# A change to a kernel

A Trainium2 kernel in raw Bass. Each change is traced through the code before it is run; then its result is given, and at the end why.

## The inputs

From the reference program:

~~~python
kernel_name = 'mk_seq_preln_d1_jaxref_r8_41d28f'
_drawn_inputs = setup_inputs
def setup_inputs(seed: int=0):
    np.random.seed(seed)
    _w = jnp.asarray
    def _L0_attn_setup():
        import jax, jax.numpy as jnp
        import numpy as np
        EMBED_DIM = 128
        NUM_HEADS = 8
        NUM_POINTS = 4
        B, N = (4, 1024)
        key = jax.random.key(seed)
        ks = jax.random.split(key, 8)
        C, H, P = (EMBED_DIM, NUM_HEADS, NUM_POINTS)
        sc = 1.0 / np.sqrt(C)
        x = jax.random.normal(ks[0], (B, N, C), dtype=jnp.float32)
        W_off = jax.random.normal(ks[1], (C, H * P * 2), dtype=jnp.float32) * sc
        b_off = jax.random.normal(ks[2], (H * P * 2,), dtype=jnp.float32) * 0.1
        W_attn = jax.random.normal(ks[3], (C, H * P), dtype=jnp.float32) * sc
        b_attn = jax.random.normal(ks[4], (H * P,), dtype=jnp.float32) * 0.1
        W_out = jax.random.normal(ks[5], (C, C), dtype=jnp.float32) * sc
        b_out = jax.random.normal(ks[6], (C,), dtype=jnp.float32) * 0.1
        return {'x': x, 'W_off': W_off, 'b_off': b_off, 'W_attn': W_attn, 'b_attn': b_attn, 'W_out': W_out, 'b_out': b_out}
    _L0_attn_in = _L0_attn_setup()
    def _L0_ffn_setup():
        import jax, jax.numpy as jnp
        import numpy as np
        B, S, D, M, E, K = (2, 256, 128, 176, 8, 2)
        key = jax.random.key(seed)
        k0, k1, k2, k3, k4 = jax.random.split(key, 5)
        scale = 0.02
        return {'x': jax.random.normal(k0, (B, S, D), dtype=jnp.float32), 'w_gate': jax.random.normal(k1, (D, E), dtype=jnp.float32) * scale, 'w_g': jax.random.normal(k2, (E, D, M), dtype=jnp.float32) * scale, 'w_u': jax.random.normal(k3, (E, D, M), dtype=jnp.float32) * scale, 'w_d': jax.random.normal(k4, (E, M, D), dtype=jnp.float32) * scale}
    _L0_ffn_in = _L0_ffn_setup()
    _d = {'L0_attn_x': _L0_attn_in['x'], 'L0_attn_W_off': _L0_attn_in['W_off'], 'L0_attn_b_off': _L0_attn_in['b_off'], 'L0_attn_W_attn': _L0_attn_in['W_attn'], 'L0_attn_b_attn': _L0_attn_in['b_attn'], 'L0_attn_W_out': _L0_attn_in['W_out'], 'L0_attn_b_out': _L0_attn_in['b_out'], 'L0_ffn_w_gate': _L0_ffn_in['w_gate'], 'L0_ffn_w_g': _L0_ffn_in['w_g'], 'L0_ffn_w_u': _L0_ffn_in['w_u'], 'L0_ffn_w_d': _L0_ffn_in['w_d']}
    _x0 = _d['L0_attn_x']
    _d['L0_attn_x'] = jax.random.normal(jax.random.fold_in(jax.random.key(seed), 1), (4, 512, 128), dtype=_x0.dtype)
    del _x0
    return _d
def setup_inputs(seed=0):
    import zlib
    import numpy as np
    out = dict(_drawn_inputs(seed))
    spreads = {}
    factors = {'L0_attn_b_attn': 4.986,
     'L0_attn_b_out': 5.002,
     'L0_ffn_w_gate': 8.0,
     'L0_ffn_w_g': 8.0,
     'L0_ffn_w_u': 8.0,
     'L0_ffn_w_d': 8.0}
    for name, (base, spread) in spreads.items():
        noise = np.random.default_rng([zlib.crc32(name.encode()), seed]).standard_normal(out[name].shape)
        drawn = base * np.exp(spread * noise) if base else spread * noise
        out[name] = jnp.asarray(drawn.astype(out[name].dtype))
    for name, factor in factors.items():
        out[name] = (out[name] * factor).astype(out[name].dtype)
    return out
~~~

## The kernel

This version passes the check below. Parts that the changes do not touch are left out, as marked.

~~~python
import concourse.bass as bass
from concourse import mybir
from contextlib import ExitStack
def deform_attn_then_moe(nc, x, w_off, b_off, w_attn, b_attn, w_out, b_out, w_gate, w_g, w_u, w_d, out):
    fp32, fp32r, bf16, i32 = (mybir.dt.float32, mybir.dt.float32r, mybir.dt.bfloat16, mybir.dt.int32)
    ALU = mybir.AluOpType
    ACT = mybir.ActivationFunctionType
    AX = mybir.AxisListType
    B, N, C = x.shape
    P = 128
    T = N // P
    NE, _, FM = w_g.shape
    HALL = NE * FM
    M = HALL // P
    HP = w_attn.shape[1]
    NP = 4
    NHD = HP // NP
    LO, HI = 16, C // 16
    JL = P // LO
    QL = HP // JL
    PIECES = 3
    GK = 2 * NE
    EPS = 1e-5
    LOWEST = -3.0e38
    LAG = 3
    NH = 3
    NS = 4
# ... lines 28 to 31 left out
    with ctx:
        def sb(name, shape, dt=fp32):
            return ctx.enter_context(nc.sbuf_tensor(name, shape, dt))
        def sem(name):
            return ctx.enter_context(nc.semaphore(name))
# ... lines 37 to 46 left out
        wgt = sb("wgt", [P, NE])
        wgt2 = sb("wgt2", [P, 2, NE], fp32r)
# ... lines 49 to 56 left out
        col = sb("col", [P, 4])
        row_n = sb("row_n", [P, HP], i32)
        seat = sb("seat", [HP, QL * JL, LO], bf16)
# ... lines 60 to 65 left out
        spread = sb("spread", [GK, HALL], fp32r)
# ... lines 67 to 94 left out
        loT = sb("loT", [HP, N], bf16)
        rep = sb("rep", [P, QL, N], bf16)
# ... lines 97 to 107 left out
        xlo = sb("xlo", [P, 2, N], fp32r)
        sc = sb("sc", [P, T, NE])
        top = sb("top", [P, T, 8])
        tkey = sb("tkey", [P, T, 8])
        kgt = sb("kgt", [P, T, NE])
        keq = sb("keq", [P, T, NE])
        key = sb("key", [P, T, NE])
        one1 = sb("one1", [P, T, NE])
        both = sb("both", [P, T, NE])
        sign = sb("sign", [P, T, NE])
        gap = sb("gap", [P, T])
        th = sb("th", [P, T])
        gs = sb("gs", [P, T, NE])
        g2 = sb("g2", [P, T, 2, NE], fp32r)
        gT = sb("gT", [GK, 2, N], fp32r)
        sg = sb("sg", [P, 2, N])
        su = sb("su", [P, 2, N])
        hh = sb("hh", [P, NH, N])
        hhi = sb("hhi", [P, NS, N], fp32r)
        hlo = sb("hlo", [P, NS, N], fp32r)
        gw = sb("gw", [P, 2, N])
        ys = sb("ys", [P, N])
        def bank(name):
            return ctx.enter_context(nc.psum_tensor(name, [P, 512], fp32))
        ps_g = [bank("ps_g0"), bank("ps_g1")]
        ps_u = [bank("ps_u0"), bank("ps_u1")]
        ps_w, ps_y = bank("ps_w"), bank("ps_y")
        ps_s = [bank("ps_s0"), bank("ps_s1")]
        ld_x = [sem(f"ld_x{b}") for b in range(B)]
        ld_p, ld_wo, ld_bo, ld_wgt = map(sem, ["ld_p", "ld_wo", "ld_bo", "ld_wgt"])
        ld_w = [sem(f"ld_w{i}") for i in range(3)]
        st_out = sem("st_out")
        pool_c, ident_ok, identb_ok, sel_ok, seat_ok, spread_ok, wcat_ok, whi_ok, wlo_ok, cwp_ok, cw_ok, wgt_ok = map(
            sem, ["pool_c", "ident_ok", "identb_ok", "sel_ok", "seat_ok", "spread_ok", "wcat_ok", "whi_ok", "wlo_ok",
                  "cwp_ok", "cw_ok", "wgt_ok"])
        dve, pool = sem("dve"), sem("pool")
        (var_ok, rs_ok, nb_ok, pr_ok, sub_ok, exp_ok, tv_ok, tp_ok, tr_ok, tbd_ok, lo_ok, wt_ok) = map(sem, [
            "var_ok", "rs_ok", "nb_ok", "pr_ok", "sub_ok", "exp_ok", "tv_ok", "tp_ok", "tr_ok", "tbd_ok", "lo_ok", "wt_ok"])
        (hi_ok, xn_ok, xnp_ok, xnT_ok, prp_ok, xb_ok, eqh_ok, aw_ok, oh_ok, look_ok, ss_ok) = map(sem, [
            "hi_ok", "xn_ok", "xnp_ok", "xnT_ok", "prp_ok", "xb_ok", "eqh_ok", "aw_ok", "oh_ok", "look_ok", "ss_ok"])
        lop_ok, loT_ok = sem("lop_ok"), sem("loT_ok")
        repp_ok, rep_ok = sem("repp_ok"), sem("rep_ok")
        (varb_ok, rsb_ok, xn2_ok, xn2p_ok, xhi_ok, xlo_ok, scp_ok, sc_ok, gap_ok, th_ok, g2_ok, gTp_ok,
         gT_ok, y_ok, yp_ok, out_ok) = map(sem, [
             "varb_ok", "rsb_ok", "xn2_ok", "xn2p_ok", "xhi_ok", "xlo_ok", "scp_ok", "sc_ok", "gap_ok",
             "th_ok", "g2_ok", "gTp_ok", "gT_ok", "y_ok", "yp_ok", "out_ok"])
        (pg_ok, pu_ok, pw_ok, gw_ok, sg_ok, su_ok, hh_ok, hhi_ok, hlo_ok, dn_ok) = map(sem, [
            "pg_ok", "pu_ok", "pw_ok", "gw_ok", "sg_ok", "su_ok", "hh_ok", "hhi_ok", "hlo_ok", "dn_ok"])
        TURNS = [(0, 1), (1, 2), (2, B)]
        PR_AT = {0: (ps_u[0], 0), 1: (ps_u[1], 0), 2: (ps_y, 0), 3: (ps_y, 256)}
        def turn(b):
            return next(i for i, (b0, b1) in enumerate(TURNS) if b < b1)
        def tiles(b0, b1):
            return slice(b0 * T, b1 * T)
        block = ctx.enter_context(nc.Block())
        @block.sync
        def _(sp):
            xv = x.rearrange("b (t p) c -> b p t c", p=P)
            sp.dma_start(xs[:, 0:T, :], xv[0]).then_inc(ld_x[0], 16)
            sp.dma_start(wp[:, 0:2 * HP], w_off).then_inc(ld_p, 16)
            sp.dma_start(wp[:, 2 * HP:3 * HP], w_attn).then_inc(ld_p, 16)
            for b in range(1, B):
                sp.dma_start(xs[:, b * T:(b + 1) * T, :], xv[b]).then_inc(ld_x[b], 16)
            sp.dma_start(raw[:, 0, :].rearrange("p (e m) -> p e m", e=NE), w_g_v).then_inc(ld_w[0], 16)
            sp.dma_start(raw[:, 1, :].rearrange("p (e m) -> p e m", e=NE), w_u_v).then_inc(ld_w[1], 16)
            sp.dma_start(raw[:, 2, :].rearrange("p (c d) -> p c d", c=M), w_d_v).then_inc(ld_w[2], 16)
            ov = out.rearrange("b (t p) c -> b p t c", p=P)
# ... lines 175 to 179 left out
        def _(eng):
# ... lines 181 to 188 left out
            eng.iota(part[:, :], pattern=[[0, 1]], base=0, channel_multiplier=1).then_inc(pool_c, 1)
            eng.iota(row_n[:, :], pattern=[[1, HP]], base=0, channel_multiplier=0).then_inc(pool_c, 1)
            eng.iota(row_hi_i[:, :, :], pattern=[[1, HI], [0, JL]], base=0, channel_multiplier=0).then_inc(pool_c, 1)
            eng.iota(rank_i[:, :], pattern=[[-1, NE]], base=NE, channel_multiplier=0).then_inc(pool_c, 1)
            eng.memset(ones[:, :], 1.0).then_inc(pool_c, 1)
            link(eng.memset(mhalf[:, :], -0.5))
# ... lines 195 to 209 left out
            def weigh_hi(b):
                eng.wait_ge(eqh_ok, b + 1)
                eng.wait_ge(wt_ok, turn(b) + 1)
                if b >= 1:
                    eng.wait_ge(ss_ok, b)
                eng.tensor_tensor(aw[:, :, :, :], eqh[:, :, :, :],
                                  wt[:, tiles(b, b + 1), :].rearrange("p t (q j) -> p (t q) j", j=JL)
                                  .unsqueeze(2).to_broadcast([P, T * QL, HI, JL]), ALU.mult).then_inc(aw_ok, 1)
            rstd(ve, mv, rs, tiles(0, 1), var_ok, 1, rs_ok)
            residual(0)
# ... lines 220 to 245 left out
        def _(act):
            act.dma_start(bp[:, 0:2 * HP], b_off.partition_broadcast(P)).then_inc(ld_p, 16)
            act.dma_start(bp[:, 2 * HP:3 * HP], b_attn.partition_broadcast(P)).then_inc(ld_p, 16)
            act.dma_start(bo[:, :], b_out.partition_broadcast(P)).then_inc(ld_bo, 16)
            act.dma_start(wgt[:, :], w_gate).then_inc(ld_wgt, 16)
            act.dma_start(wo[:, :], w_out).then_inc(ld_wo, 16)
            A = nc.scalar.activation
            def channels(b):
                act.wait_ge(xnp_ok, b + 1)
                A(xnT[:, b, :], ps_g[b % 2][:, :], ACT.Copy).then_inc(xnT_ok, 1)
            def norm1(b):
                act.wait_ge(nb_ok, 1)
                act.wait_ge(xnp_ok, b - 1)
                for t in range(b * T, (b + 1) * T):
                    A(xn[:, t % (2 * T), :], xs[:, t, :], ACT.Identity, bias=nb[:, t:t + 1], scale=rs[:, t:t + 1]
                      ).then_inc(xn_ok, 1)
            def exps(i):
                t = tiles(*TURNS[i])
                act.wait_ge(sub_ok, i + 1)
                A(ex[:, t, :, :], ex[:, t, :, :], ACT.Exp).then_inc(exp_ok, 1)
            def weights_hi(i):
                act.wait_ge(ld_w[i], 16)
                A(whi[:, i, :], raw[:, i, :], ACT.Copy).then_inc(whi_ok, 1)
            def low_T(b):
                act.wait_ge(lop_ok, b + 1)
                if b >= 1:
                    act.wait_ge(repp_ok, QL * b)
                A(loT[:, :], ps_s[1][0:HP, 0:256].bitcast(bf16), ACT.Copy).then_inc(loT_ok, 1)
            def digits(b, q0, q1):
                for q in range(q0, q1):
                    act.wait_ge(repp_ok, b * QL + q + 1)
                    if b >= 1 and q == 0:
                        act.wait_ge(oh_ok, b)
                    A(rep[:, q, :], ps_s[q % 2][:, :], ACT.Copy).then_inc(rep_ok, 1)
            def x_hi(b):
                act.wait_ge(xn2p_ok, b + 1)
                if b >= 2:
                    act.wait_ge(pu_ok, M * (b - 1))
                A(xhi[:, b % 2, :], ps_s[0][:, :], ACT.Copy).then_inc(xhi_ok, 1)
            def split(b):
                act.wait_ge(gap_ok, b + 1)
                A(th[:, :], gap[:, :], ACT.Tanh, scale=0.5).then_inc(th_ok, 1)
            def gates_T(b):
                act.wait_ge(gTp_ok, b + 1)
                if b >= 2:
                    act.wait_ge(pw_ok, M * (b - 1))
                A(gT[:, b % 2, :], ps_s[1][0:GK, :], ACT.Copy).then_inc(gT_ok, 1)
            channels(0)
            weights_hi(0)
            channels(1)
            exps(0)
            low_T(0)
            digits(0, 0, QL)
            weights_hi(1)
            norm1(2)
            exps(1)
            low_T(1)
            channels(2)
            norm1(3)
            digits(1, 0, QL)
            channels(3)
            x_hi(0)
            weights_hi(2)
            exps(2)
            act.wait_ge(ident_ok, 1)
            A(warm[:, :], ident[:, 0:1], ACT.Silu)
            split(0)
            def high(j):
                act.wait_ge(hh_ok, j + 1)
                if j >= NS:
                    act.wait_ge(dn_ok, j - NS + 1)
                A(hhi[:, j % NS, :], hh[:, j % NH, :], ACT.Copy).then_inc(hhi_ok, 1)
            def y_out(b):
                act.wait_ge(dn_ok, M * (b + 1))
                if b >= 1:
                    act.wait_ge(yp_ok, b)
                A(ys[:, :], ps_y[:, :], ACT.Copy).then_inc(y_ok, 1)
            def gate(j):
                act.wait_ge(pw_ok, j + 1)
                if j >= 2:
                    act.wait_ge(hh_ok, j - 1)
                A(gw[:, j % 2, :], ps_w[:, :], ACT.Copy).then_inc(gw_ok, 1)
            for b in range(B):
                for m in range(M):
                    k = b * M + m
                    act.wait_ge(pg_ok, k + 1)
                    if k >= 2:
                        act.wait_ge(su_ok, k - 1)
                    A(sg[:, k % 2, :], ps_g[k % 2][:, :], ACT.Silu).then_inc(sg_ok, 1)
                    if k == 1:
                        gates_T(0)
                        gate(0)
                    if k >= 1:
                        gate(k)
                        high(k - 1)
                    if m == 2 and b >= 1:
                        y_out(b - 1)
                    if b + 1 < B:
                        if m == 6:
                            x_hi(b + 1)
                        if m == 8:
                            split(b + 1)
# ... lines 348 to 359 left out
        def _(eng):
            n = [0]
            V = nc.vector
            def did(ins):
                n[0] += 1
                ins.then_inc(dve, 1)
                return n[0]
            def after(step):
                eng.wait_ge(dve, step)
            def link(ins):
                after(did(ins))
# ... lines 371 to 383 left out
            def neg_bias(t):
                eng.wait_ge(rs_ok, 3)
                V.scalar_tensor_tensor(out=nb[:, t], in0=mv[:, t, 0], scalar=-1.0, in1=rs[:, t],
                                       op0=ALU.mult, op1=ALU.mult).then_inc(nb_ok, 1)
            def norm1(b):
                eng.wait_ge(rs_ok, turn(b) + 1)
                if b >= 2:
                    eng.wait_ge(xnp_ok, b - 1)
                normalise(xn, xs, mv, rs, b, xn_ok)
            def norm2(b):
                eng.wait_ge(rsb_ok, b + 1)
                if b >= 1:
                    eng.wait_ge(xn2p_ok, b)
                normalise(xn2, x2, mvb, rsb, b, xn2_ok)
            def project(i):
                b0, b1 = TURNS[i]
                eng.wait_ge(prp_ok, b1)
                u, o = PR_AT[b0]
                nt = (b1 - b0) * T
                V.tensor_tensor(pr[:, tiles(b0, b1), :],
                                u[:, o:o + nt * 2 * HP].rearrange("p (t n) -> p t n", t=nt),
                                bcat[:, :].unsqueeze(1).to_broadcast([P, nt, 2 * HP]), ALU.add).then_inc(pr_ok, 1)
                eng.wait_ge(pr_ok, i + 1)
            step = {}
            def clamp(i):
                t = tiles(*TURNS[i])
                step["cc"] = did(V.tensor_scalar(cc[:, t, :], pr[:, t, 0:HP], C - 1.0, -float(C), ALU.min, ALU.max))
            def magnitude(i):
                t = tiles(*TURNS[i])
                after(step["cc"])
                step["ia"] = did(V.scalar_tensor_tensor(out=ia[:, t, :], in0=cc[:, t, :], scalar=-1.0,
                                                        in1=cc[:, t, :], op0=ALU.mult, op1=ALU.max))
            def to_int(i):
                t = tiles(*TURNS[i])
                after(step["ia"])
                step["ii"] = did(V.tensor_copy(ii[:, t, :], ia[:, t, :]))
                step["ng"] = did(V.tensor_scalar(ng[:, t, :], cc[:, t, :], -1.0, -float(C), ALU.is_le, ALU.mult))
            def rounded_up(i):
                t = tiles(*TURNS[i])
                after(step["ii"])
                step["ig"] = did(V.tensor_tensor(ig[:, t, :], ii[:, t, :], ia[:, t, :], ALU.is_gt))
            def wrap_by(i):
                t = tiles(*TURNS[i])
                after(step["ng"])
                step["fl"] = did(V.tensor_tensor(fl[:, t, :], ii[:, t, :], ng[:, t, :], ALU.add))
            def wrap(i):
                t = tiles(*TURNS[i])
                after(step["fl"])
                step["cc"] = did(V.tensor_tensor(cc[:, t, :], fl[:, t, :], ig[:, t, :], ALU.subtract))
            def index(i):
                t = tiles(*TURNS[i])
                after(step["cc"])
                step["ix"] = did(V.scalar_tensor_tensor(out=ix[:, t, :], in0=cc[:, t, :], scalar=-1.0,
                                                        in1=cc[:, t, :], op0=ALU.mult, op1=ALU.max))
            def high_digit(i):
                t = tiles(*TURNS[i])
                after(step["ix"])
                step["ih"] = did(V.tensor_scalar(ih[:, t, :], ix[:, t, :], 4, None, ALU.arith_shift_right))
            def both_digits(i):
                t = tiles(*TURNS[i])
                after(step["ih"])
                V.scalar_tensor_tensor(out=lo[:, t, :], in0=ih[:, t, :], scalar=-float(LO), in1=ix[:, t, :],
                                       op0=ALU.mult, op1=ALU.add).then_inc(lo_ok, 1)
                V.tensor_copy(hi[:, t, :], ih[:, t, :]).then_inc(hi_ok, 1)
            def logits(t):
                return pr[:, t, HP:2 * HP].rearrange("p t (h q) -> p t h q", q=NP)
            def points_max(i):
                t = tiles(*TURNS[i])
                step["mx"] = did(V.tensor_reduce(mx[:, t, :], logits(t), AX.X, ALU.max))
            def points_sub(i):
                t = tiles(*TURNS[i])
                after(step["mx"])
                nt = t.stop - t.start
                V.tensor_tensor(ex[:, t, :, :], logits(t), mx[:, t, :].unsqueeze(3).to_broadcast([P, nt, NHD, NP]),
                                ALU.subtract).then_inc(sub_ok, 1)
            def points_sum(i):
                t = tiles(*TURNS[i])
                eng.wait_ge(exp_ok, i + 1)
                step["sm"] = did(V.tensor_reduce(sm[:, t, :], ex[:, t, :, :], AX.X, ALU.add))
            def points_inv(i):
                t = tiles(*TURNS[i])
                after(step["sm"])
                step["sm"] = did(V.reciprocal(sm[:, t, :], sm[:, t, :]))
            def points_out(i):
                t = tiles(*TURNS[i])
                after(step["sm"])
                nt = t.stop - t.start
                V.tensor_tensor(wt[:, t, :].rearrange("p t (h q) -> p t h q", q=NP), ex[:, t, :, :],
                                sm[:, t, :].unsqueeze(3).to_broadcast([P, nt, NHD, NP]), ALU.mult
                                ).then_inc(wt_ok, 1)
            def table_in(i):
                b0, b1 = TURNS[i]
                eng.wait_ge(xnT_ok, b1)
                V.tensor_tensor(tv[:, b0:b1, :], own[:, :].unsqueeze(1).to_broadcast([P, b1 - b0, HI]),
                                xnT[:, b0:b1, 0:1].to_broadcast([P, b1 - b0, HI]), ALU.mult).then_inc(tv_ok, 1)
            def table_got(i):
                b0, b1 = TURNS[i]
                eng.wait_ge(tp_ok, i + 1)
                V.tensor_copy(tr[:, b0:b1, 0, :], ps_w[:, b0 * HI:b1 * HI].rearrange("p (b a) -> p b a", a=HI)
                              ).then_inc(tr_ok, 1)
            def table_1(i):
                b0, b1 = TURNS[i]
                eng.wait_ge(tr_ok, i + 1)
                step["t1"] = did(V.tensor_copy(t3[:, b0:b1, 0, :], tr[:, b0:b1, 0, :]))
            def table_rest(i):
                b0, b1 = TURNS[i]
                after(step["t1"])
                step["tr1"] = did(V.tensor_tensor(tr[:, b0:b1, 1, :], tr[:, b0:b1, 0, :], t3[:, b0:b1, 0, :],
                                                  ALU.subtract))
            def table_2(i):
                b0, b1 = TURNS[i]
                after(step["tr1"])
                step["t2"] = did(V.tensor_copy(t3[:, b0:b1, 1, :], tr[:, b0:b1, 1, :]))
            def table_3(i):
                b0, b1 = TURNS[i]
                after(step["t2"])
                step["t3"] = did(V.tensor_tensor(t3[:, b0:b1, 2, :], tr[:, b0:b1, 1, :], t3[:, b0:b1, 1, :],
                                                 ALU.subtract))
            def table_out(i):
                b0, b1 = TURNS[i]
                after(step["t3"])
                k = (b1 - b0) * PIECES
                V.tensor_tensor(tbd[:, b0:b1, :, :, :].rearrange("p b k a j -> p (b k) a j"),
                                own[:, :].unsqueeze(1).unsqueeze(1).to_broadcast([P, k, HI, JL]),
                                t3[:, b0:b1, :, :].rearrange("p b k a -> p (b k) a").unsqueeze(3)
                                .to_broadcast([P, k, HI, JL]), ALU.mult).then_inc(tbd_ok, 1)
            def hi_onehot(b):
                eng.wait_ge(hi_ok, turn(b) + 1)
                if b >= 1:
                    eng.wait_ge(aw_ok, b)
                V.tensor_tensor(eqh[:, :, :, :], row_hi[:, :, :].unsqueeze(1).to_broadcast([P, T * QL, HI, JL]),
                                hi[:, tiles(b, b + 1), :].rearrange("p t (q j) -> p (t q) j", j=JL)
                                .unsqueeze(2).to_broadcast([P, T * QL, HI, JL]), ALU.is_equal).then_inc(eqh_ok, 1)
            def lo_onehot(b):
                eng.wait_ge(rep_ok, QL * (b + 1))
                if b >= 1:
                    eng.wait_ge(look_ok, b * T // 2)
                V.tensor_scalar(oh[:, :, :], rep[:, :, :], col[:, 0:1], None, ALU.is_equal).then_inc(oh_ok, 1)
            def attend(b):
                eng.wait_ge(aw_ok, b + 1)
                w = QL * HI * JL
                for t in range(T):
                    if t % 2 == 0:
                        eng.wait_ge(look_ok, b * T // 2 + t // 2 + 1)
                    ins = V.tensor_tensor_reduce(junk[:, t, :], aw[:, t * QL:(t + 1) * QL, :, :]
                                                 .rearrange("p q a j -> p (q a j)"),
                                                 ps_s[t // 2][:, t % 2 * w:(t % 2 + 1) * w], 1.0, 0.0,
                                                 ALU.mult, ALU.add, ss[:, b * T + t:b * T + t + 1])
                ins.then_inc(ss_ok, 1)
            def add_attention(b):
                eng.wait_ge(ss_ok, b + 1)
                eng.wait_ge(xb_ok, b + 1)
                for u in range(b * T, (b + 1) * T):
                    ins = did(V.scalar_tensor_tensor(out=x2[:, u, :], in0=cw[:, :], scalar=ss[:, u:u + 1],
                                                     in1=xb[:, u, :], op0=ALU.mult, op1=ALU.add))
                step["x2"] = ins
            def stats2(b):
                after(step["x2"])
                stats(x2, st6b, mvb, b * T, (b + 1) * T).then_inc(varb_ok, 1)
            def x_lo(b):
                eng.wait_ge(xhi_ok, b + 1)
                if b >= 2:
                    eng.wait_ge(pu_ok, M * (b - 1))
                V.tensor_tensor(xlo[:, b % 2, :], ps_s[0][:, :], xhi[:, b % 2, :].bitcast(fp32), ALU.subtract
                                ).then_inc(xlo_ok, 1)
            def wide(v):
                return v.unsqueeze(2).to_broadcast([P, T, NE])
            def best(b):
                eng.wait_ge(scp_ok, b + 1)
                V.tensor_reduce(sc[:, :, :], ps_s[1][:, 0:T * 2 * NE].rearrange("p (t k e) -> p t e k", t=T, k=2),
                                AX.X, ALU.add).then_inc(sc_ok, 1)
                eng.wait_ge(sc_ok, b + 1)
                for t in range(T):
                    ins = V.max(top[:, t, :], sc[:, t, :])
                link(ins)
                V.tensor_tensor(gap[:, :], top[:, :, 0], top[:, :, 1], ALU.subtract).then_inc(gap_ok, 1)
                s1 = did(V.tensor_tensor(keq[:, :, :], sc[:, :, :], wide(top[:, :, 1]), ALU.is_equal))
                did(V.tensor_tensor(kgt[:, :, :], sc[:, :, :], wide(top[:, :, 1]), ALU.is_gt))
                after(s1)
                link(V.tensor_tensor(keq[:, :, :], keq[:, :, :], rank[:, :].unsqueeze(1).to_broadcast([P, T, NE]),
                                     ALU.mult))
                link(V.scalar_tensor_tensor(out=key[:, :, :], in0=kgt[:, :, :], scalar=2.0 * NE, in1=keq[:, :, :],
                                            op0=ALU.mult, op1=ALU.add))
                for t in range(T):
                    ins = V.max(tkey[:, t, :], key[:, t, :])
                link(ins)
            def chosen(b):
                did(V.tensor_tensor(both[:, :, :], key[:, :, :], wide(tkey[:, :, 1]), ALU.is_ge))
                link(V.tensor_tensor(one1[:, :, :], key[:, :, :], wide(tkey[:, :, 0]), ALU.is_ge))
                step["sign"] = did(V.scalar_tensor_tensor(out=sign[:, :, :], in0=one1[:, :, :], scalar=2.0,
                                                          in1=both[:, :, :], op0=ALU.mult, op1=ALU.subtract))
            def gates(b):
                eng.wait_ge(th_ok, b + 1)
                after(step["sign"])
                link(V.tensor_tensor(gs[:, :, :], sign[:, :, :], wide(th[:, :]), ALU.mult))
                link(V.tensor_tensor(gs[:, :, :], gs[:, :, :], both[:, :, :], ALU.add))
                if b >= 1:
                    eng.wait_ge(gTp_ok, b)
                link(V.tensor_scalar(g2[:, :, 0, :], gs[:, :, :], 0.5, None, ALU.mult))
                V.scalar_tensor_tensor(out=g2[:, :, 1, :], in0=gs[:, :, :], scalar=0.5,
                                       in1=g2[:, :, 0, :].bitcast(fp32), op0=ALU.mult, op1=ALU.subtract
                                       ).then_inc(g2_ok, 1)
            def stats1(b):
                eng.wait_ge(ld_x[b], 16)
                return stats(xs, st6, mv, b * T, (b + 1) * T)
# ... lines 589 to 607 left out
            V.tensor_scalar(sel_lo[:, :].rearrange("p (j b) -> p j b", b=LO),
                            row_n[:, 0:LO].unsqueeze(1).to_broadcast([P, JL, LO]), col[:, 0:1], None,
                            ALU.is_equal).then_inc(sel_ok, 1)
            table_in(0)
            norm1(1)
# ... lines 613 to 619 left out
            rounded_up(0)
            table_1(0)
            wrap_by(0)
            V.tensor_copy(identb[:, :], ident[:, :]).then_inc(identb_ok, 1)
            wrap(0)
            table_rest(0)
            index(0)
            table_2(0)
            high_digit(0)
            table_3(0)
            both_digits(0)
            V.tensor_scalar(seat[:, :, :], row_n[0:HP, :].unsqueeze(2).to_broadcast([HP, QL * JL, LO]),
                            col[0:HP, 3:4], None, ALU.is_equal).then_inc(seat_ok, 1)
            points_sum(0)
            hi_onehot(0)
            points_inv(0)
            table_out(0)
            points_out(0)
            did(stats1(2))
            stats1(3).then_inc(var_ok, 1)
            lo_onehot(0)
            project(1)
            clamp(1)
            points_max(1)
            magnitude(1)
            points_sub(1)
            to_int(1)
            neg_bias(tiles(2, B))
            rounded_up(1)
            table_in(1)
            wrap_by(1)
            V.tensor_copy(cw[:, :], ps_y[:, 0:C]).then_inc(cw_ok, 1)
            wrap(1)
            table_got(1)
            index(1)
            high_digit(1)
            both_digits(1)
            attend(0)
            eng.wait_ge(cw_ok, 1)
            add_attention(0)
            stats2(0)
            points_sum(1)
            table_1(1)
            hi_onehot(1)
            points_inv(1)
            points_out(1)
            norm2(0)
            table_rest(1)
            table_in(2)
            table_2(1)
            lo_onehot(1)
            table_3(1)
            x_lo(0)
            eng.wait_ge(ld_wgt, 16)
            V.tensor_copy(wgt2[:, 0, :], wgt[:, :]).then_inc(wgt_ok, 1)
            table_out(1)
            eng.wait_ge(wgt_ok, 1)
            V.tensor_tensor(wgt2[:, 1, :], wgt[:, :], wgt2[:, 0, :].bitcast(fp32), ALU.subtract).then_inc(wgt_ok, 1)
            project(2)
            points_max(2)
            points_sub(2)
            best(0)
            chosen(0)
            table_got(2)
            V.tensor_scalar(spread[:, :].rearrange("k (e m) -> k e m", e=NE),
                            row_n[0:GK, 0:NE].unsqueeze(2).to_broadcast([GK, NE, FM]), col[0:GK, 1:2], None,
                            ALU.is_equal).then_inc(spread_ok, 1)
            def emit(b):
                t = tiles(b, b + 1)
                eng.wait_ge(yp_ok, b + 1)
                V.tensor_tensor(x2[:, t, :], ps_s[0][:, :].rearrange("p (t c) -> p t c", t=T), x2[:, t, :], ALU.add
                                ).then_inc(out_ok, 1)
            def up(k):
                eng.wait_ge(sg_ok, k + 1)
                eng.wait_ge(pu_ok, k + 1)
                V.tensor_tensor(su[:, k % 2, :], sg[:, k % 2, :], ps_u[k % 2][:, :], ALU.mult).then_inc(su_ok, 1)
            def gated(k):
                eng.wait_ge(su_ok, k + 1)
                eng.wait_ge(gw_ok, k + 1)
                if k >= NH:
                    eng.wait_ge(hlo_ok, k - NH + 1)
                V.tensor_tensor(hh[:, k % NH, :], su[:, k % 2, :], gw[:, k % 2, :], ALU.mult).then_inc(hh_ok, 1)
            for b in range(B):
                for m in range(M):
                    k = b * M + m
                    if k >= 2:
                        gated(k - 1)
                    up(k)
                    if k == 0:
                        gates(0)
                        clamp(2)
                    if k == 1:
                        gated(0)
                    if b == 0:
                        if m == 0:
                            magnitude(2)
                            table_1(2)
                        if m == 1:
                            to_int(2)
                            table_rest(2)
                        if m == 2:
                            rounded_up(2)
                            wrap_by(2)
                            table_2(2)
                        if m == 3:
                            wrap(2)
                            table_3(2)
                        if m == 4:
                            index(2)
                            points_sum(2)
                        if m == 5:
                            high_digit(2)
                            points_inv(2)
                        if m == 6:
                            both_digits(2)
                            points_out(2)
                        if m == 7:
                            table_out(2)
                    if b + 1 < B:
                        if m == 1:
                            attend(b + 1)
                        if m == 2:
                            add_attention(b + 1)
                        if m == 3:
                            stats2(b + 1)
                        if m == 5:
                            norm2(b + 1)
                        if m == 6:
                            x_lo(b + 1)
                        if m == 7:
                            best(b + 1)
# ... lines 751 to 763 left out
        def _(pe):
            def mm(o, l, r, start=True, stop=True):
                return nc.tensor.matmul(o, l, r, start=start, stop=stop)
            def channels(b):
                if b >= 2:
                    pe.wait_ge(xnT_ok, b - 1)
                for t in range(T):
                    pe.wait_ge(xn_ok, b * T + t + 1)
                    last = nc.tensor.transpose(ps_g[b % 2][:, t * P:(t + 1) * P], xn[:, b % 2 * T + t, :], ident[:, :])
                last.then_inc(xnp_ok, 1)
            def project(b):
                pe.wait_ge(xnT_ok, b + 1)
                u, o = PR_AT[b]
                if b == 2:
                    pe.wait_ge(cw_ok, 1)
                for t in range(T):
                    last = mm(u[:, o + t * 2 * HP:o + (t + 1) * 2 * HP], xnT[:, b, t * P:(t + 1) * P],
                              wcat[:, :])
                last.then_inc(prp_ok, 1)
            def table(i):
                b0, b1 = TURNS[i]
                pe.wait_ge(tv_ok, i + 1)
                if i >= 1:
                    pe.wait_ge(tr_ok, i)
                mm(ps_w[:, b0 * HI:b1 * HI], sel_lo[:, :],
                   tv[:, b0:b1, :].rearrange("p b a -> p (b a)")).then_inc(tp_ok, 1)
            def turn_lo(b):
                pe.wait_ge(lo_ok, turn(b) + 1)
                if b == 1:
                    pe.wait_ge(ss_ok, 1)
                if b >= 2:
                    pe.wait_ge(sc_ok, b)
                for t in range(T):
                    last = nc.tensor.transpose(ps_s[1][0:HP, t * 64:(t + 1) * 64].bitcast(bf16),
                                               lo[:, b * T + t, :], identb[:, :])
                last.then_inc(lop_ok, 1)
            def replicate(b, q0, q1):
                for q in range(q0, q1):
                    if q == 0:
                        pe.wait_ge(loT_ok, b + 1)
                        if b == 1:
                            pe.wait_ge(ss_ok, 1)
                        if b >= 2:
                            pe.wait_ge(xlo_ok, b)
                    if q >= 2:
                        pe.wait_ge(rep_ok, b * QL + q - 1)
                    mm(ps_s[q % 2][:, :], seat[:, q * JL:(q + 1) * JL, :].rearrange("k c b -> k (c b)"), loT[:, :]
                       ).then_inc(repp_ok, 1)
            def look(b):
                pe.wait_ge(oh_ok, b + 1)
                pe.wait_ge(tbd_ok, turn(b) + 1)
                if b >= 1:
                    pe.wait_ge(gT_ok, b)
                w = HI * JL
                for t in range(T):
                    for q in range(QL):
                        at = (t % 2) * QL * w + q * w
                        for i in range(PIECES):
                            last = mm(ps_s[t // 2][:, at:at + w], oh[:, q, t * P:(t + 1) * P],
                                      tbd[:, b, i, :, :].rearrange("p a j -> p (a j)"),
                                      start=(i == 0), stop=(i == PIECES - 1))
                    if t % 2 == 1:
                        last.then_inc(look_ok, 1)
            def turn_x(b):
                if b == 0:
                    pe.wait_ge(rep_ok, 2 * QL - 1)
                if b >= 2:
                    pe.wait_ge(out_ok, b - 1)
                for t in range(T):
                    pe.wait_ge(xn2_ok, b * T + t + 1)
                    last = nc.tensor.transpose(ps_s[0][:, t * P:(t + 1) * P], xn2[:, t, :], ident[:, :])
                last.then_inc(xn2p_ok, 1)
            def scores(b):
                pe.wait_ge(xhi_ok, b + 1)
                pe.wait_ge(xlo_ok, b + 1)
                if b == 0:
                    pe.wait_ge(rep_ok, 2 * QL)
                w2 = wgt2[:, :, :].rearrange("p k e -> p (k e)")
                for t in range(T):
                    at = slice(t * 2 * NE, (t + 1) * 2 * NE)
                    mm(ps_s[1][:, at], xhi[:, b % 2, t * P:(t + 1) * P], w2, start=True, stop=False)
                    last = mm(ps_s[1][:, at], xlo[:, b % 2, t * P:(t + 1) * P], w2, start=False, stop=True)
                last.then_inc(scp_ok, 1)
            def turn_g(b):
                pe.wait_ge(g2_ok, b + 1)
                if 1 <= b < B - 1:
                    pe.wait_ge(rep_ok, (b + 2) * QL)
                for t in range(T):
                    last = nc.tensor.transpose(ps_s[1][0:GK, t * P:(t + 1) * P],
                                               g2[:, t, :, :].rearrange("p k e -> p (k e)").bitcast(fp32),
                                               ident[:, :])
                last.then_inc(gTp_ok, 1)
            def turn_y(b):
                pe.wait_ge(y_ok, b + 1)
                if b + 2 < B:
                    pe.wait_ge(ss_ok, b + 3)
                if b == B - 1:
                    pe.wait_ge(out_ok, b)
                for t in range(T):
                    last = nc.tensor.transpose(ps_s[0][:, t * P:(t + 1) * P], ys[:, t * P:(t + 1) * P], ident[:, :])
                last.then_inc(yp_ok, 1)
            pe.wait_ge(ident_ok, 1)
            channels(0)
            pe.wait_ge(wcat_ok, 2)
            project(0)
            pe.wait_ge(sel_ok, 1)
            table(0)
            channels(1)
            pe.wait_ge(pool_c, 5)
            pe.wait_ge(ld_wo, 16)
            mm(ps_y[:, 0:C], ones[:, :], wo[:, :]).then_inc(cwp_ok, 1)
            project(1)
            pe.wait_ge(identb_ok, 1)
            turn_lo(0)
            pe.wait_ge(seat_ok, 1)
            replicate(0, 0, QL)
            look(0)
            table(1)
            turn_lo(1)
            channels(2)
            replicate(1, 0, QL)
            channels(3)
            project(2)
            turn_x(0)
            project(3)
            table(2)
            pe.wait_ge(wgt_ok, 2)
            scores(0)
            def down(j):
                c = j % M
                pe.wait_ge(hhi_ok, j + 1)
                if c == 0 and j > 0:
                    pe.wait_ge(y_ok, j // M)
                wh, wl = (w[:, 2, c * P:(c + 1) * P] for w in (whi, wlo))
                mm(ps_y[:, :], wh, hhi[:, j % NS, :], start=(c == 0), stop=False)
                mm(ps_y[:, :], wl, hhi[:, j % NS, :], start=False, stop=False)
                pe.wait_ge(hlo_ok, j + 1)
                mm(ps_y[:, :], wh, hlo[:, j % NS, :], start=False, stop=(c == M - 1)).then_inc(dn_ok, 1)
            def gate(k):
                if k == 0:
                    pe.wait_ge(spread_ok, 1)
                    pe.wait_ge(tr_ok, len(TURNS))
                else:
                    pe.wait_ge(gw_ok, k)
                pe.wait_ge(gT_ok, k // M + 1)
                m = k % M
                mm(ps_w[:, :], spread[:, m * P:(m + 1) * P], gT[:, k // M % 2, :]).then_inc(pw_ok, 1)
            for b in range(B):
                for m in range(M):
                    k = b * M + m
                    xh, xl = xhi[:, b % 2, :], xlo[:, b % 2, :]
                    cols = slice(m * P, (m + 1) * P)
                    for i, (ps, ok, free) in enumerate([(ps_g, pg_ok, sg_ok), (ps_u, pu_ok, su_ok)]):
                        if k >= 2:
                            pe.wait_ge(free, k - 1)
                        elif k == 0:
                            pe.wait_ge(wlo_ok, i + 1)
                        if i == 1 and k < 2:
                            pe.wait_ge(pr_ok, k + 1)
                        mm(ps[k % 2][:, :], whi[:, i, cols], xh, start=True, stop=False)
                        mm(ps[k % 2][:, :], wlo[:, i, cols], xh, start=False, stop=False)
                        mm(ps[k % 2][:, :], whi[:, i, cols], xl, start=False, stop=True).then_inc(ok, 1)
                    if k == 1:
                        turn_g(0)
                        gate(0)
                    if k >= 1:
                        gate(k)
                    if k == LAG:
                        pe.wait_ge(wlo_ok, 3)
                        pe.wait_ge(pr_ok, 3)
                    if k >= LAG:
                        down(k - LAG)
                    if m == 3 and b >= 1:
                        turn_y(b - 1)
                    if b + 1 < B:
                        if m == 1:
                            look(b + 1)
                        if m == 6:
                            turn_x(b + 1)
                        if m == 7:
                            scores(b + 1)
                        if m == 10:
                            turn_g(b + 1)
                    if b + 2 < B:
                        if m == 7:
                            turn_lo(b + 2)
                        if m == 8:
                            replicate(b + 2, 0, 2)
                        if m == 9:
                            replicate(b + 2, 2, 4)
            for j in range(B * M - LAG, B * M):
                down(j)
            turn_y(B - 1)
_INS = ['L0_attn_x', 'L0_attn_W_off', 'L0_attn_b_off', 'L0_attn_W_attn', 'L0_attn_b_attn', 'L0_attn_W_out',
        'L0_attn_b_out', 'L0_ffn_w_gate', 'L0_ffn_w_g', 'L0_ffn_w_u', 'L0_ffn_w_d']
def kernel(**inputs):
# ... lines 960 to 965 left out
    for name in _INS:
        a = _np.ascontiguousarray(inputs[name])
        arrays[f"in_{name}_dram"] = a
        args.append(nc.dram_tensor(f"in_{name}_dram", a.shape, _mybir.dt.from_np(a.dtype), kind="ExternalInput").ap())
    shape = arrays[f"in_{_INS[0]}_dram"].shape
    args.append(nc.dram_tensor("out_0_dram", shape, _mybir.dt.float32, kind="ExternalOutput").ap())
# ... lines 972 to 975 left out
~~~

## The check

Each version is built for the chip and then run in the instruction-level simulator with its race detector on. The run must end, and the outputs must be finite and agree with the reference within bounds. A version can fail by a data race, a semaphore race, a deadlock, NaN or inf, wrong values, a read of memory that it has not written, or a refusal by the build. The simulator fills memory that was never written with NaN and refuses most reads of bytes that still belong to an earlier tile. The race detector takes semaphore waits and drains, with what follows from them, as order. Queue order serves between TensorE's matmuls and transposes, except in the row-tile case below; on another engine it does not order a compute instruction's write after an earlier compute instruction's read, whatever the distance. It also counts as data races, when nothing orders them, two engines on one PSUM bank and 32-partition quadrant, reads included; two matmuls from different row tiles of one tiling mode into one bank and quadrant; and two Pool instructions in which different Q7 cores both read or both write the same 16 partitions, the cores being counted from each operand's start partition. A wait on an engine's compute instruction covers its earlier compute instructions. Most reads of SBUF or PSUM bytes last written under another tensor's name are refused, padding included.

## Change 1, to the kernel above

~~~diff
--- before.py
+++ after.py
@@ -155,6 +155,8 @@
             "pg_ok", "pu_ok", "pw_ok", "gw_ok", "sg_ok", "su_ok", "hh_ok", "hhi_ok", "hlo_ok", "dn_ok"])
         TURNS = [(0, 1), (1, 2), (2, B)]
         PR_AT = {0: (ps_u[0], 0), 1: (ps_u[1], 0), 2: (ps_y, 0), 3: (ps_y, 256)}
+        DIGITS_AT = {b: ps_s for b in range(B)}
+        DIGITS_AT[1] = ps_u
         def turn(b):
             return next(i for i, (b0, b1) in enumerate(TURNS) if b < b1)
         def tiles(b0, b1):
@@ -270,13 +272,13 @@
                 act.wait_ge(lop_ok, b + 1)
                 if b >= 1:
                     act.wait_ge(repp_ok, QL * b)
-                A(loT[:, :], ps_s[1][0:HP, 0:256].bitcast(bf16), ACT.Copy).then_inc(loT_ok, 1)
+                A(loT[:, :], DIGITS_AT[b][1][0:HP, 0:256].bitcast(bf16), ACT.Copy).then_inc(loT_ok, 1)
             def digits(b, q0, q1):
                 for q in range(q0, q1):
                     act.wait_ge(repp_ok, b * QL + q + 1)
                     if b >= 1 and q == 0:
                         act.wait_ge(oh_ok, b)
-                    A(rep[:, q, :], ps_s[q % 2][:, :], ACT.Copy).then_inc(rep_ok, 1)
+                    A(rep[:, q, :], DIGITS_AT[b][q % 2][:, :], ACT.Copy).then_inc(rep_ok, 1)
             def x_hi(b):
                 act.wait_ge(xn2p_ok, b + 1)
                 if b >= 2:
@@ -299,11 +301,12 @@
             weights_hi(1)
             norm1(2)
             exps(1)
+            channels(2)
             low_T(1)
-            channels(2)
             norm1(3)
-            digits(1, 0, QL)
+            digits(1, 0, 2)
             channels(3)
+            digits(1, 2, QL)
             x_hi(0)
             weights_hi(2)
             exps(2)
@@ -334,8 +337,11 @@
                     A(sg[:, k % 2, :], ps_g[k % 2][:, :], ACT.Silu).then_inc(sg_ok, 1)
                     if k == 1:
                         gates_T(0)
+                    if k == 2:
                         gate(0)
-                    if k >= 1:
+                        gate(1)
+                        high(0)
+                    if k >= 2:
                         gate(k)
                         high(k - 1)
                     if m == 2 and b >= 1:
@@ -632,7 +638,11 @@
                             col[0:HP, 3:4], None, ALU.is_equal).then_inc(seat_ok, 1)
             points_sum(0)
             hi_onehot(0)
+            V.tensor_scalar(spread[:, :].rearrange("k (e m) -> k e m", e=NE),
+                            row_n[0:GK, 0:NE].unsqueeze(2).to_broadcast([GK, NE, FM]), col[0:GK, 1:2], None,
+                            ALU.is_equal).then_inc(spread_ok, 1)
             points_inv(0)
+            eng.wait_ge(ld_wgt, 16)
             table_out(0)
             points_out(0)
             did(stats1(2))
@@ -650,7 +660,6 @@
             wrap_by(1)
             V.tensor_copy(cw[:, :], ps_y[:, 0:C]).then_inc(cw_ok, 1)
             wrap(1)
-            table_got(1)
             index(1)
             high_digit(1)
             both_digits(1)
@@ -659,31 +668,28 @@
             add_attention(0)
             stats2(0)
             points_sum(1)
+            table_got(1)
+            hi_onehot(1)
             table_1(1)
-            hi_onehot(1)
             points_inv(1)
             points_out(1)
             norm2(0)
             table_rest(1)
             table_in(2)
             table_2(1)
-            lo_onehot(1)
+            V.tensor_copy(wgt2[:, 0, :], wgt[:, :]).then_inc(wgt_ok, 1)
             table_3(1)
-            x_lo(0)
-            eng.wait_ge(ld_wgt, 16)
-            V.tensor_copy(wgt2[:, 0, :], wgt[:, :]).then_inc(wgt_ok, 1)
-            table_out(1)
             eng.wait_ge(wgt_ok, 1)
             V.tensor_tensor(wgt2[:, 1, :], wgt[:, :], wgt2[:, 0, :].bitcast(fp32), ALU.subtract).then_inc(wgt_ok, 1)
+            table_out(1)
+            x_lo(0)
+            lo_onehot(1)
             project(2)
             points_max(2)
             points_sub(2)
             best(0)
             chosen(0)
             table_got(2)
-            V.tensor_scalar(spread[:, :].rearrange("k (e m) -> k e m", e=NE),
-                            row_n[0:GK, 0:NE].unsqueeze(2).to_broadcast([GK, NE, FM]), col[0:GK, 1:2], None,
-                            ALU.is_equal).then_inc(spread_ok, 1)
             def emit(b):
                 t = tiles(b, b + 1)
                 eng.wait_ge(yp_ok, b + 1)
@@ -702,21 +708,22 @@
             for b in range(B):
                 for m in range(M):
                     k = b * M + m
-                    if k >= 2:
+                    if k >= 3:
                         gated(k - 1)
                     up(k)
                     if k == 0:
                         gates(0)
+                    if k == 1:
                         clamp(2)
-                    if k == 1:
+                    if k == 2:
                         gated(0)
+                        gated(1)
                     if b == 0:
-                        if m == 0:
+                        if m == 1:
+                            table_1(2)
                             magnitude(2)
-                            table_1(2)
-                        if m == 1:
+                            table_rest(2)
                             to_int(2)
-                            table_rest(2)
                         if m == 2:
                             rounded_up(2)
                             wrap_by(2)
@@ -736,9 +743,9 @@
                         if m == 7:
                             table_out(2)
                     if b + 1 < B:
-                        if m == 1:
+                        if m == (2 if b == 0 else 1):
                             attend(b + 1)
-                        if m == 2:
+                        if m == (3 if b == 0 else 2):
                             add_attention(b + 1)
                         if m == 3:
                             stats2(b + 1)
@@ -790,24 +797,22 @@
             def turn_lo(b):
                 pe.wait_ge(lo_ok, turn(b) + 1)
                 if b == 1:
-                    pe.wait_ge(ss_ok, 1)
+                    pe.wait_ge(pr_ok, 2)
                 if b >= 2:
                     pe.wait_ge(sc_ok, b)
                 for t in range(T):
-                    last = nc.tensor.transpose(ps_s[1][0:HP, t * 64:(t + 1) * 64].bitcast(bf16),
+                    last = nc.tensor.transpose(DIGITS_AT[b][1][0:HP, t * 64:(t + 1) * 64].bitcast(bf16),
                                                lo[:, b * T + t, :], identb[:, :])
                 last.then_inc(lop_ok, 1)
             def replicate(b, q0, q1):
                 for q in range(q0, q1):
                     if q == 0:
                         pe.wait_ge(loT_ok, b + 1)
-                        if b == 1:
-                            pe.wait_ge(ss_ok, 1)
                         if b >= 2:
                             pe.wait_ge(xlo_ok, b)
                     if q >= 2:
                         pe.wait_ge(rep_ok, b * QL + q - 1)
-                    mm(ps_s[q % 2][:, :], seat[:, q * JL:(q + 1) * JL, :].rearrange("k c b -> k (c b)"), loT[:, :]
+                    mm(DIGITS_AT[b][q % 2][:, :], seat[:, q * JL:(q + 1) * JL, :].rearrange("k c b -> k (c b)"), loT[:, :]
                        ).then_inc(repp_ok, 1)
             def look(b):
                 pe.wait_ge(oh_ok, b + 1)
@@ -826,7 +831,7 @@
                         last.then_inc(look_ok, 1)
             def turn_x(b):
                 if b == 0:
-                    pe.wait_ge(rep_ok, 2 * QL - 1)
+                    pe.wait_ge(ss_ok, 1)
                 if b >= 2:
                     pe.wait_ge(out_ok, b - 1)
                 for t in range(T):
@@ -836,8 +841,6 @@
             def scores(b):
                 pe.wait_ge(xhi_ok, b + 1)
                 pe.wait_ge(xlo_ok, b + 1)
-                if b == 0:
-                    pe.wait_ge(rep_ok, 2 * QL)
                 w2 = wgt2[:, :, :].rearrange("p k e -> p (k e)")
                 for t in range(T):
                     at = slice(t * 2 * NE, (t + 1) * 2 * NE)
@@ -878,12 +881,13 @@
             pe.wait_ge(seat_ok, 1)
             replicate(0, 0, QL)
             look(0)
+            channels(2)
+            turn_lo(1)
             table(1)
-            turn_lo(1)
-            channels(2)
-            replicate(1, 0, QL)
+            project(2)
+            replicate(1, 0, 2)
             channels(3)
-            project(2)
+            replicate(1, 2, QL)
             turn_x(0)
             project(3)
             table(2)
@@ -919,14 +923,16 @@
                         elif k == 0:
                             pe.wait_ge(wlo_ok, i + 1)
                         if i == 1 and k < 2:
-                            pe.wait_ge(pr_ok, k + 1)
+                            pe.wait_ge(rep_ok, 2 * QL)
                         mm(ps[k % 2][:, :], whi[:, i, cols], xh, start=True, stop=False)
                         mm(ps[k % 2][:, :], wlo[:, i, cols], xh, start=False, stop=False)
                         mm(ps[k % 2][:, :], whi[:, i, cols], xl, start=False, stop=True).then_inc(ok, 1)
                     if k == 1:
                         turn_g(0)
+                    if k == 2:
                         gate(0)
-                    if k >= 1:
+                        gate(1)
+                    if k >= 2:
                         gate(k)
                     if k == LAG:
                         pe.wait_ge(wlo_ok, 3)
@@ -936,7 +942,7 @@
                     if m == 3 and b >= 1:
                         turn_y(b - 1)
                     if b + 1 < B:
-                        if m == 1:
+                        if m == (2 if b == 0 else 1):
                             look(b + 1)
                         if m == 6:
                             turn_x(b + 1)
~~~

### Trace

1. Hunks in the diff's order.
- `DIGITS_AT`: batch 1's digit staging moves from `ps_s` to `ps_u`.
- `low_T`, `digits` (ACT): read `DIGITS_AT[b]`.
- ACT prologue: `channels(2)` before `low_T(1)`; `digits(1)` split around `channels(3)`.
- ACT main loop: `gate(0)`, `gate(1)`, `high(0)` move to k == 2.
- DVE prologue: `spread` and the `ld_wgt` wait move up; `table_got(1)` moves down; `wgt2`, `x_lo(0)`, `lo_onehot(1)`, `table_out(1)` are reordered.
- DVE main loop: `gated(0)` and `gated(1)` after `up(2)`; `clamp(2)`, `magnitude(2)`, `table_1(2)`, `attend(1)`, `add_attention(1)` shift.
- PE `turn_lo`, `replicate`, `turn_x`, `scores`: banks and waits change.
- PE prologue: `channels(2)`, `turn_lo(1)`, `table(1)`, `project(2)`, split `replicate(1)`.
- PE main loop: `rep_ok` wait replaces `pr_ok`; gates at k == 2; `look(1)` at m == 2.

2. Do the `ps_u` banks become free in time for batch 1's digits? `project(0)` fills `ps_u[0]` and `project(1)` fills `ps_u[1]`. DVE reads them and raises `pr_ok` to 1 and 2. `turn_lo(1)` waits `pr_ok` 2, and the replicates follow it on PE. `replicate` q=0 waits `loT_ok` 2, so q=1 does not overwrite `ps_u[1]` before `low_T(1)` has read it. q=2 waits `rep_ok` 5 and q=3 waits 6, which are the copies of q=0 and q=1. This handover is ordered.

3. Do the gate/up matmuls take `ps_u` back safely? For k=0 and k=1, `pe.wait_ge(rep_ok, 2 * QL)` asks for 8, which is four copies of batch 0 and four of batch 1. All ACT reads of both banks are then complete. From k=2, `su_ok` k-1 frees each bank. Closed.

4. Does dropping the `rep_ok` waits expose `ps_s`? `attend(0)` reads both banks and its last instruction raises `ss_ok` to 1. `turn_x(0)` now waits that before writing `ps_s[0]`; `scores(0)` follows on PE and writes `ps_s[1]`. Batch 0's digit copies were complete before `look(0)`, through `oh_ok` 1 and `rep_ok` 4. Closed by `pe.wait_ge(ss_ok, 1)`.

5. Can the prologue deadlock?
- PE `channels(2)` needs ACT `norm1(2)`, which needs `nb_ok` from DVE before `table_in(1)`. Nothing DVE does up to there needs PE beyond `project(1)`.
- `turn_lo(1)` needs `lo_ok` 2, raised before `attend(0)`.
- `table_got(1)` needs `tp_ok` 2, from `table(1)`, whose `tv_ok` 2 is already raised.
- `project(2)` needs `xnT_ok` 3 and `cw_ok`, both available.
- ACT `digits(1, 0, 2)` precedes `channels(3)`, matching PE's `replicate(1, 0, 2)` then `channels(3)`.
- `table_in(2)` needs `xnT_ok` 4, which ACT reaches without DVE's later work.
- `x_lo(0)` needs `xhi_ok` 1, through `turn_x(0)` and `norm2(0)`, already issued.
No cycle appears.

6. Moved operands in the DVE prologue. The `ld_wgt` wait now stands before `table_out(0)`, so it precedes the `wgt` copy on the same engine. `wgt2[:, 1]` still waits `wgt_ok` 1. The moved `spread` reads `row_n` and `col[0:GK, 1:2]`; the writer of `col` is in lines left out, and `seat` and `sel_lo` already read other columns of it by then. No visible line writes `col` after this point. `lo_onehot(1)` still waits `rep_ok` 8 and `look_ok` 2.

7. Main loop waits at k=2. PE: the k=2 matmuls, then `gate(0)`, `gate(1)` on `gw_ok` 1, `gate(2)` on `gw_ok` 2. ACT: Silu for k=2, `gate(0)`, `gate(1)`, `high(0)` on `hh_ok` 1, `gate(2)` with `hh_ok` 1, `high(1)` on `hh_ok` 2. DVE: `up(2)` needs `sg_ok` 3, raised by that Silu before ACT's gates; then `gated(0)` and `gated(1)` need `gw_ok` 1 and 2. Every wait can be met, so this does not hang. `gw` has two slots: `gate(2)` overwrites slot 0 after `hh_ok` 1, which is right.

8. Does `su` with two slots survive the delayed `gated`? `up(k)` writes `su[:, k % 2, :]`, and `gated(k)` reads `su[:, k % 2, :]`. Before the change, DVE ran `up(0)`, `up(1)`, `gated(0)`, `gated(1)`, `up(2)`. After it:
- k=0: `up(0)` writes slot 0, `su_ok` 1.
- k=1: `up(1)` writes slot 1, `su_ok` 2; no gated.
- k=2: `if k >= 3` skips the gated call; `up(2)` writes slot 0, `su_ok` 3; then `gated(0)` reads slot 0, and `gated(1)` reads slot 1.
So product 0 is overwritten by product 2 before `gated(0)` has read it, on every schedule in program order. `hh[:, 0]` would be silu(gate 2)·up 2·gw 0, and `down(0)` would add a wrong block to batch 0.

9. Is `up(2)` before `gated(0)` also ordered for the detector? `gated(0)` waits `su_ok` at `k + 1`, that is 1, which `up(0)` already met. Its other wait, `gw_ok` 1, follows ACT's `gate(0)`, from `pw_ok` 1, from PE's `gate(0)`. That chain rests on the k=2 matmuls (`su_ok` 1), `tr_ok` 3 and `gT_ok` 1; none waits on `su_ok` 3. Between the two instructions there is no drain, since `up(2)` is followed at once by `gated(0)` in the k == 2 trip. The Trainium skill's page on VectorE states that the pipeline DRAIN does not make a same-engine read after write safe and that a semaphore is needed; the kernel itself links other such DVE pairs with `after`. So the write of `su[:, 0, :]` by `up(2)` and its read by `gated(0)` are unordered: a data race in SBUF.

10. Does the fault recur? At k=3 `gated(2)` comes before `up(3)`, waits `su_ok` 3 and reads slot 0, which is current. At the last trip, k=43, `gated(42)` again precedes `up(43)`. Only the k=2 trip is affected. The write of slot 0 by `up(2)` against the write by `up(0)` is ordered, since `up(2)` waits `sg_ok` 3 and that Silu waited `su_ok` 1.

11. Remaining moves. `clamp(2)` precedes `magnitude(2)` in trip 1 and `after(step["cc"])` links them. `table_1(2)` to `table_rest(2)` is linked through `t1`. `attend(1)` at m == 2 waits `look_ok` 3 and 4, and PE's `look(1)` at m == 2 needs `oh_ok` 2, `tbd_ok` 2 and `gT_ok` 1, all raised earlier. `add_attention(1)` comes before `stats2(1)` in the m == 3 trip.

12. Weighing. The bank move closes through `pr_ok` 2 and `rep_ok` 8. The fault is `gated(0)` after `up(2)` on the two-slot `su`. It brings both a wrong product and an unordered write and read. With the detector on, the unordered pair is met in trip k=2, long before outputs are compared. The forecast is a data race, with wrong values as the alternative if the detector took the queue order for this pair.

Verdict before the run: it fails with a data race (chance of passing: 3 in 100).

### Result

The version failed with a data race.

~~~text
RaceCondition: Single-core race (core 0)
READ(su) without proper synchronization with prior op WRITE(su) which is DVE instruction #172, but this READ is only synchronized with DVE instructions through #168.
Prior Instruction I-1073 : DVE TensorTensor wait:S[pu_ok]>=3 out=[dt.float32@su_set:[[1024, 128], [1, 512]]] in=[dt.float32@sg_set:[[1024, 128], [1, 512]], dt.float32@ps_u0_set:[[512, 128], [1, 512]]] op=AluOpType.mult  update:S[su_ok]++1
Current Instruction I-1076 : DVE TensorTensor wait:S[gw_ok]>=1 out=[dt.float32@hh_set:[[1536, 128], [1, 512]]] in=[dt.float32@su_set:[[1024, 128], [1, 512]], dt.float32@gw_set:[[1024, 128], [1, 512]]] op=AluOpType.mult  update:S[hh_ok]++1
~~~

## Trying a fix

Steps 8 and 9 found this fault. I-1073 (`pu_ok` 3) is `up(2)`, writing `su` as DVE #172; I-1076 (`gw_ok` 1) is `gated(0)`, covered only through #168. Both products must be read, and those reads finished, before `up(2)`.

~~~diff
--- before.py
+++ after.py
@@ -709,4 +709,8 @@
                 for m in range(M):
                     k = b * M + m
+                    if k == 2:
+                        gated(0)
+                        gated(1)
+                        eng.wait_ge(hh_ok, 2)
                     if k >= 3:
                         gated(k - 1)
@@ -716,7 +720,4 @@
                     if k == 1:
                         clamp(2)
-                    if k == 2:
-                        gated(0)
-                        gated(1)
                     if b == 0:
                         if m == 1:
~~~

Reordering alone would leave a write after read: Silu 2 now precedes `high(0)`, so `sg_ok` 3 no longer covers `gated(0)`. Waiting `hh_ok` 2 closes that. `gw_ok` 1 and 2 need PE's k=2 matmuls and ACT's gates, none of which needs `up(2)`, so no cycle appears. From `up(3)`, `high(1)` precedes Silu 3 and restores the usual order. The remaining risk is a later fault hidden until now, perhaps in the left-out loop lines. Chance of passing: 88 in 100.

The patched version passed the check.

The pass confirms the new order in trip k=2, not a chip's behaviour, since the patched version was not run on a chip. The patch cures the fault. "Both products must be read" asks too much: `up(2)` overwrites only slot 0, so `hh_ok` 1 would do. It gives up the hunk's `up(2)` ahead of the gates: `up(2)` now waits behind `gw_ok` 2. No run tested the other hunks alone.

## Why change 1 failed

The deciding rule is that a DVE read behind a DVE write of the same bytes needs a wait that covers that write, or a drain; the race detector enforces it, and the VectorE page of the Trainium skill says that the pipeline flush after each DVE op does not make such a read safe, while a semaphore does. A wait on `su_ok` 3 would order the pair yet leave the wrong product. Before change 1, `gated(0)` preceded `up(2)`, and `high(0)` came before Silu 2. A chip would be harmed (not run): program order overwrites product 0.

The trace in hindsight. Step 8 found the slot reuse, and step 9 the missing order that the message reports.

False: step 5, "Nothing DVE does up to there needs PE beyond `project(1)`". `lo_onehot(0)` comes before `neg_bias(tiles(2, B))` on DVE and waits `rep_ok` 4, so it needs `replicate(0, 0, QL)`, which PE issues after `project(1)`. The absence of a cycle there still holds, because that replicate precedes `channels(2)` on PE.

Step 6 leans on left-out lines for the writer of `col`. The pass of the patched version, which keeps every other move, settles the simulator's doubts on the bank move, the waits and `spread`. Step 8's wrong product is a second fault, which the patched version does not have, since `gated(0)` reads slot 0 before `up(2)` writes it.

To carry over. When a consumer is moved later past new producer calls in a loop, count the producer writes from the one that it needs up to its read, that one included, and compare that with the buffer's slots; a wait on an old semaphore count does not cover the newest write.
